# Reordering the start-up chain of the attention kernel: first-image normalisation shift moved between engines, first low-part split, first score tile interleaved

A Trainium2 kernel in raw Bass, reviewed for correctness before it was run.

## The reference

~~~python
import numpy as np
import jax
import jax.numpy as jnp
def _softmax(x, axis=-1):
    return jax.nn.softmax(x, axis=axis)
def _gelu(x):
    return jax.nn.gelu(x, approximate=True)
def _silu(x):
    return jax.nn.silu(x)
def _sigmoid(x):
    return jax.nn.sigmoid(x)
def _layernorm(x, axis=-1, eps=1e-05):
    m = jnp.mean(x, axis=axis, keepdims=True)
    v = jnp.var(x, axis=axis, keepdims=True)
    return (x - m) / jnp.sqrt(v + eps)
def _scatter_add(tgt, idx, src, axis=0):
    return tgt.at[idx].add(src)
def _segment_sum(src, seg, n):
    return jax.ops.segment_sum(src, seg, n)
kernel_name = 'mk_conv_seq_d1_conv_nchw256_r2_f9725c'
def setup_inputs(seed: int=0):
    np.random.seed(seed)
    _w = jnp.asarray
    def _rec_inputs():
        import jax
        import jax.numpy as jnp
        _gk = jax.random.key(seed)
        x = -0.0002928 + 1 * jax.random.normal(jax.random.fold_in(_gk, 1), (4, 128, 32, 32), jnp.float32)
        return x
    x = _rec_inputs()
    def _L0_conv_setup():
        import jax, jax.numpy as jnp
        import numpy as np
        DIM = 128
        GROUPS = 32
        EPS = 1e-06
        key = jax.random.key(seed)
        ks = jax.random.split(key, 7)
        B, C, H, W = (4, DIM, 32, 32)
        s = 1.0 / np.sqrt(C)
        return {'x': jax.random.normal(ks[0], (B, C, H, W), dtype=jnp.float32), 'gamma': jnp.ones((C,), dtype=jnp.float32), 'beta': jnp.zeros((C,), dtype=jnp.float32), 'w_qkv': jax.random.normal(ks[1], (3 * C, C), dtype=jnp.float32) * s, 'b_qkv': jnp.zeros((3 * C,), dtype=jnp.float32), 'w_proj': jax.random.normal(ks[2], (C, C), dtype=jnp.float32) * s, 'b_proj': jnp.zeros((C,), dtype=jnp.float32)}
    _L0_conv_all = _L0_conv_setup()
    _L0_conv_in = {k: v for k, v in _L0_conv_all.items() if k in ('gamma', 'beta', 'w_qkv', 'b_qkv', 'w_proj', 'b_proj')}
    del _L0_conv_all
    return {'x': x, 'L0_conv_gamma': _L0_conv_in['gamma'], 'L0_conv_beta': _L0_conv_in['beta'], 'L0_conv_w_qkv': _L0_conv_in['w_qkv'], 'L0_conv_b_qkv': _L0_conv_in['b_qkv'], 'L0_conv_w_proj': _L0_conv_in['w_proj'], 'L0_conv_b_proj': _L0_conv_in['b_proj']}
def reference(x, L0_conv_gamma, L0_conv_beta, L0_conv_w_qkv, L0_conv_b_qkv, L0_conv_w_proj, L0_conv_b_proj):
    import jax
    import jax.numpy as jnp
    def _L0_conv_ref(x, gamma, beta, w_qkv, b_qkv, w_proj, b_proj):
        import jax, jax.numpy as jnp
        import numpy as np
        DIM = 128
        GROUPS = 32
        EPS = 1e-06
        B, C, H, W = x.shape
        N = H * W
        scale = jnp.asarray(C, x.dtype) ** 0.5
        h = x.reshape(B, GROUPS, C // GROUPS, N)
        mu = h.mean(axis=(2, 3), keepdims=True)
        var = h.var(axis=(2, 3), keepdims=True)
        h = (h - mu) * jax.lax.rsqrt(var + EPS)
        h = h.reshape(B, C, N) * gamma[None, :, None] + beta[None, :, None]
        qkv = jnp.einsum('oc,bcn->bon', w_qkv, h) + b_qkv[None, :, None]
        qkv = qkv.reshape(B, 3, C, N)
        q = qkv[:, 0].transpose(0, 2, 1)
        k = qkv[:, 1].transpose(0, 2, 1)
        v = qkv[:, 2].transpose(0, 2, 1)
        attn = jnp.einsum('bqc,bkc->bqk', q, k) / scale
        attn = jax.nn.softmax(attn, axis=-1)
        out = jnp.einsum('bqk,bkc->bqc', attn, v)
        out = out.transpose(0, 2, 1)
        out = jnp.einsum('oc,bcn->bon', w_proj, out) + b_proj[None, :, None]
        return x + out.reshape(B, C, H, W)
    def _gn(v, G=32, eps=1e-05):
        B_, C_, H_, W_ = v.shape
        g = v.reshape(B_, G, C_ // G, H_, W_)
        m = jnp.mean(g, axis=(2, 3, 4), keepdims=True)
        s = jnp.var(g, axis=(2, 3, 4), keepdims=True)
        return ((g - m) / jnp.sqrt(s + eps)).reshape(v.shape)
    def _ln_c(v, eps=1e-06):
        m = jnp.mean(v, axis=1, keepdims=True)
        s = jnp.var(v, axis=1, keepdims=True)
        return (v - m) / jnp.sqrt(s + eps)
    def _ln_t(v, eps=1e-05):
        m = jnp.mean(v, axis=-1, keepdims=True)
        s = jnp.var(v, axis=-1, keepdims=True)
        return (v - m) / jnp.sqrt(s + eps)
    def _to_tokens(v):
        B_, C_, H_, W_ = v.shape
        return v.reshape(B_, C_, H_ * W_).transpose(0, 2, 1)
    def _from_tokens(t, like):
        B_, C_, H_, W_ = like.shape
        return t.transpose(0, 2, 1).reshape(B_, C_, H_, W_)
    x = _L0_conv_ref(x, L0_conv_gamma, L0_conv_beta, L0_conv_w_qkv, L0_conv_b_qkv, L0_conv_w_proj, L0_conv_b_proj)
    return x
_drawn_inputs = setup_inputs
def setup_inputs(seed=0):
    import zlib
    import numpy as np
    out = dict(_drawn_inputs(seed))
    spreads = {'L0_conv_gamma': (1.0, 0.2),
     'L0_conv_beta': (0.0, 0.1),
     'L0_conv_b_qkv': (0.0, 0.1),
     'L0_conv_b_proj': (0.0, 0.1)}
    factors = {}
    for name, (base, spread) in spreads.items():
        noise = np.random.default_rng([zlib.crc32(name.encode()), seed]).standard_normal(out[name].shape)
        drawn = base * np.exp(spread * noise) if base else spread * noise
        out[name] = jnp.asarray(drawn.astype(out[name].dtype))
    for name, factor in factors.items():
        out[name] = (out[name] * factor).astype(out[name].dtype)
    return out
~~~

## The kernel before

This version passed the check below.

Parts that the change does not touch are left out, as marked.

~~~python
from contextlib import ExitStack
import math
import concourse.bass as bass
from concourse import mybir
ALU = mybir.AluOpType
ACT = mybir.ActivationFunctionType
F32 = mybir.dt.float32
BF16 = mybir.dt.bfloat16
F16 = mybir.dt.float16
U32 = mybir.dt.uint32
AX_X = mybir.AxisListType.X
P = 128
B = 4
N = 1024
GROUP = 4
EPS = 1e-6
HALF = 512
TILES = N // P
CT = HALF // P
G = B * TILES
SLOTS = 2
RING = 4
PT_RING = 6
LAG = 4
LAST = G - 1
LATE = G - 4
Z_BOUND = math.sqrt(GROUP * N)
T_MAX = 2.0
C_PER_A = P * Z_BOUND
V_MAX = 4.0
FIRST_WARM = 6
SECOND_WARM = 3
THIRD_WARM = 3
WARM_UP = 6
KEEP_WARM = 4
TINY = 1e-30
G_TINY = 1e-12
LOG2_P = 10
def attention_block(nc, x, gamma, beta, w_qkv, b_qkv, w_proj, b_proj, out):
    x_d = x.rearrange("b c h w -> b c (h w)")
    out_d = out.rearrange("b c h w -> b c (h w)")
    col = lambda v: v.rearrange("(c a) -> c a", a=1)
    with ExitStack() as ctx:
        def sb(name, shape, dt=F32):
            return ctx.enter_context(nc.sbuf_tensor(name, shape, dt))
        def pb(name, shape, dt=F32):
            return ctx.enter_context(nc.psum_tensor(name, shape, dt))
        def sem(name):
            return ctx.enter_context(nc.semaphore(name))
        x_sb = sb("x_sb", [P, B * N])
        wqkv_sb = sb("wqkv_sb", [P, 3, P])
        wp_sb = sb("wp_sb", [P, P])
        gamma_c = sb("gamma_c", [P, 1])
# ... lines 54 to 56 left out
        g_inv = sb("g_inv", [P, 1])
        gs = sb("gs", [P, 1])
        s2 = sb("s2", [P, 1])
        esc_s = sb("esc_s", [P, 2])
# ... lines 61 to 66 left out
        onesb = sb("onesb", [P, P], BF16)
        a_diag = sb("a_diag", [P, P], BF16)
        w_diag = sb("w_diag", [P, P], BF16)
        warm = sb("warm", [P, HALF], F16)
        zero32 = sb("zero32", [P, P])
        group_avg = sb("group_avg", [P, P])
        group_sum = sb("group_sum", [P, P // GROUP])
        minus_half = sb("minus_half", [P, 1])
        wpT = sb("wpT", [P, P])
        a_raw = sb("a_raw", [P, P])
        w_raw = sb("w_raw", [P, P])
        c_raw = sb("c_raw", [P, 1])
        c_abs = sb("c_abs", [P, 1])
        nmr = sb("nmr", [P, 2])
        w_n = sb("w_n", [P, P])
        ct = sb("ct", [P, 1])
        bo = sb("bo", [P, 1])
        a_rowmax = sb("a_rowmax", [P, 1])
        a_max = sb("a_max", [P, 4])
        w_max = sb("w_max", [P, 4])
        a_inv = sb("a_inv", [P, 1])
        w_inv = sb("w_inv", [P, 1])
        a_hi = sb("a_hi", [P, P], F16)
        a_lo = sb("a_lo", [P, P], F16)
        w_hi = sb("w_hi", [P, P], F16)
# ... lines 92 to 98 left out
        var_in = sb("var_in", [P, B])
        neg_mean = sb("neg_mean", [P, B])
        var_eps = sb("var_eps", [P, B])
        rstd = sb("rstd", [P, B])
        rg = sb("rg", [P, B])
        z32 = sb("z32", [P, N])
# ... lines 105 to 143 left out
        consts = sem("consts")
        const_dve = sem("const_dve")
        const_warm = sem("const_warm")
        half_ready = sem("half_ready")
        a_psum = sem("a_psum")
        c_psum = sem("c_psum")
        wpT_psum = sem("wpT_psum")
        w_psum = sem("w_psum")
        bo_psum = sem("bo_psum")
        araw_ready = sem("araw_ready")
        esc_ready = sem("esc_ready")
        bo_ready = sem("bo_ready")
        ct_ready = sem("ct_ready")
        amax_row = sem("amax_row")
        adiag_ready = sem("adiag_ready")
        wdiag_ready = sem("wdiag_ready")
        amax_psum = sem("amax_psum")
        wmax_psum = sem("wmax_psum")
        craw_ready = sem("craw_ready")
        cabs_ready = sem("cabs_ready")
        nmr_ready = sem("nmr_ready")
        wn_ready = sem("wn_ready")
        amax_ready = sem("amax_ready")
        amax_all = sem("amax_all")
        amax_safe = sem("amax_safe")
        ainv_ready = sem("ainv_ready")
        ahi_ready = sem("ahi_ready")
        a_ready = sem("a_ready")
        wpT_ready = sem("wpT_ready")
        wraw_ready = sem("wraw_ready")
        wmax_ready = sem("wmax_ready")
        wmax_all = sem("wmax_all")
        wmax_safe = sem("wmax_safe")
        winv_ready = sem("winv_ready")
# ... lines 178 to 181 left out
        mean_psum = sem("mean_psum")
        dev_ready = sem("dev_ready")
        var_ready = sem("var_ready")
        var_psum = sem("var_psum")
        mean_ready = sem("mean_ready")
        vareps_ready = sem("vareps_ready")
        rstd_ready = sem("rstd_ready")
        rg_ready = sem("rg_ready")
        z_ready = sem("z_ready")
        zhi_ready = sem("zhi_ready")
        zlo_ready = sem("zlo_ready")
        z_second = sem("z_second")
        t_psum = sem("t_psum")
        thi_ready = sem("thi_ready")
        tlo_ready = sem("tlo_ready")
        v_psum = sem("v_psum")
        vhi_ready = sem("vhi_ready")
        vlo_ready = sem("vlo_ready")
        scores_ready = sem("scores_ready")
        max_ready = sem("max_ready")
        bias_ready = sem("bias_ready")
        exp_ready = sem("exp_ready")
        phi_ready = sem("phi_ready")
        plo_ready = sem("plo_ready")
        hi_transposed = [sem(f"hi_transposed{i}") for i in range(RING)]
# ... lines 207 to 227 left out
        def z_part(b, half):
            return b * 2 + half if b else 1
        def t_part(b, half):
            return b * 2 + half + 2
        def wait(eng, s, value):
# ... lines 233 to 241 left out
        def _(sp):
            w_d = w_qkv.rearrange("(t o) c -> o t c", t=3)
            for half in range(2):
                cols = slice(half * HALF, (half + 1) * HALF)
                sp.dma_start(x_sb[:, cols], x_d[0, :, cols]).then_inc(x_first[half], 16)
            sp.dma_start(wqkv_sb[:, 0:2], w_d[:, 0:2]).then_inc(wqk_loaded, 16)
            sp.dma_start(wp_sb[:], w_proj).then_inc(wp_loaded, 16)
            sp.dma_start(wqkv_sb[:, 2], w_d[:, 2]).then_inc(wv_loaded, 16)
            sp.dma_start(bv_c[:], col(b_qkv[2 * P:3 * P])).then_inc(o_loaded, 16)
            sp.dma_start(bp_c[:], col(b_proj)).then_inc(o_loaded, 16)
# ... lines 252 to 269 left out
        def _(pool):
# ... lines 271 to 274 left out
            def power(b):
                pool.wait_ge(vareps_ready, b + 1)
                nc.gpsimd.tensor_tensor(rstd[:, b:b + 1], var_eps[:, b:b + 1], minus_half[:], ALU.pow
                                        ).then_inc(rstd_ready, 1)
                pool.wait_ge(rstd_ready, b + 1)
                pool.wait_ge(gs_ready, 1)
                nc.gpsimd.tensor_tensor(rg[:, b:b + 1], rstd[:, b:b + 1], gs[:], ALU.mult).then_inc(rg_ready, 1)
            def shift(b):
                pool.wait_ge(rg_ready, b + 1)
                pool.wait_ge(mean_ready, b + 1)
                nc.gpsimd.tensor_tensor(nmr[:, b:b + 1], neg_mean[:, b:b + 1], rg[:, b:b + 1], ALU.mult
                                        ).then_inc(nmr_ready, 1)
            def normalise(b, half):
                pool.wait_ge(rg_ready, b + 1)
                pool.wait_ge(zlo_ready, b * 2)
                cols = slice(half * HALF, (half + 1) * HALF)
                nc.gpsimd.tensor_scalar(z32[:, cols], x_sb[:, b * N + half * HALF:b * N + (half + 1) * HALF],
                                        neg_mean[:, b:b + 1], rg[:, b:b + 1], ALU.add, ALU.mult
                                        ).then_inc(z_ready, 1)
            def z_high(b, half):
                cols = slice(half * HALF, (half + 1) * HALF)
                pool.wait_ge(z_ready, z_part(b, half))
                nc.gpsimd.tensor_copy(z_hi[:, b * N + half * HALF:b * N + (half + 1) * HALF], z32[:, cols]
                                      ).then_inc(zhi_ready, 1)
            def z_low(b, half):
                to = slice(b * N + half * HALF, b * N + (half + 1) * HALF)
                pool.wait_ge(z_ready, z_part(b, half))
                pool.wait_ge(zhi_ready, b * 2 + half + 1)
                nc.gpsimd.tensor_tensor(z_lo[:, to], z32[:, half * HALF:(half + 1) * HALF], z_hi[:, to],
                                        ALU.subtract).then_inc(zlo_ready, 1)
            def p_low(g):
                pool.wait_ge(phi_ready, g + 1)
                wait(pool, lo_transposed[g % RING], 16 * (g // RING))
                nc.gpsimd.tensor_tensor(p_hl[:, g % RING, 1], probs[:, g % RING], p_hl[:, g % RING, 0],
                                        ALU.subtract).then_inc(plo_ready, 1)
            pool.wait_ge(ginv_ready, 1)
            nc.gpsimd.tensor_tensor(gs[:], gamma_c[:], g_inv[:], ALU.mult).then_inc(gs_ready, 1)
            pool.wait_ge(half_ready, 1)
            power(0)
            shift(0)
            nc.gpsimd.tensor_scalar(z32[:, HALF:N], x_sb[:, HALF:N], neg_mean[:, 0:1], rg[:, 0:1],
                                    ALU.add, ALU.mult).then_inc(z_second, 1)
            pool.wait_ge(gmax_safe, 1)
            nc.gpsimd.tensor_tensor(s2[:], g_max[:, 1:2], g_max[:, 1:2], ALU.mult).then_inc(s2_ready, 1)
            pool.wait_ge(s2_ready, 1)
            nc.gpsimd.tensor_scalar(esc_s[:, 0:1], s2[:], 1.0 / math.sqrt(P), None, ALU.mult).then_inc(escs_ready, 1)
            nc.gpsimd.tensor_scalar(esc_s[:, 1:2], s2[:], -1.0 / math.sqrt(P), None, ALU.mult
                                    ).then_inc(escs_ready, 1)
            pool.wait_ge(wmax_ready, 1)
            nc.gpsimd.tensor_scalar(w_diag[:], ident32[:], w_max[:, 0:1], None, ALU.mult).then_inc(wdiag_ready, 1)
            pool.wait_ge(winv_ready, 1)
            pool.wait_ge(wraw_ready, 1)
# ... lines 327 to 330 left out
            pool.wait_ge(whi_ready, 1)
            nc.gpsimd.tensor_tensor(w_lo[:], w_n[:], w_hi[:], ALU.subtract).then_inc(w_ready, 1)
            for g in range(G):
                b, s = divmod(g, TILES)
# ... lines 335 to 338 left out
                if g == 1:
                    power(1)
                    shift(1)
                if g in (3, 4):
                    normalise(1, g - 3)
                    z_low(1, g - 3)
                if s == 7 and b + 2 < B:
                    power(b + 2)
                    normalise(b + 2, 0)
                if b >= 1 and b + 1 < B:
                    if s == 0:
                        normalise(b + 1, 1)
                    if s in (1, 3):
                        z_high(b + 1, s // 2)
                    if s in (2, 4):
                        z_low(b + 1, s // 2 - 1)
        @block.scalar
        def _(act):
            act.dma_start(gamma_c[:], col(gamma)).then_inc(gcol_loaded, 16)
            act.dma_start(bq_c[:], col(b_qkv[0:P])).then_inc(c_loaded, 16)
            act.dma_start(beta_c[:], col(beta)).then_inc(c_loaded, 16)
            def z_high(b, half):
                act.wait_ge(nmr_ready, b + 1)
                cols = slice(b * N + half * HALF, b * N + (half + 1) * HALF)
                nc.scalar.activation(z_hi[:, cols], x_sb[:, cols], ACT.Identity, bias=nmr[:, b:b + 1],
                                     scale=rg[:, b:b + 1]).then_inc(zhi_ready, 1)
            def t_high(b, half):
                act.wait_ge(t_psum, t_part(b, half))
                first = P if b == 0 and half == 0 else 0
                nc.scalar.activation(t_hi[:, b * N + half * HALF + first:b * N + (half + 1) * HALF],
                                     misc[:, half, first:HALF], ACT.Identity, bias=ct[:]).then_inc(thi_ready, 1)
            def v_high(b, half):
                act.wait_ge(v_psum, b * 2 + half + 1)
                nc.scalar.activation(v_hi[:, b * N + half * HALF:b * N + (half + 1) * HALF], misc[:, half],
                                     ACT.Copy).then_inc(vhi_ready, 1)
            def exponentials(g):
                if g == 0:
                    act.wait_ge(esc_ready, 2)
                act.wait_ge(bias_ready, g + 1)
                wait(act, plo_ready, g - RING + 1)
                nc.scalar.activation(probs[:, g % RING], scores[:, g % SLOTS], ACT.Exp, bias=exp_bias[:, g:g + 1],
                                     scale=esc[:], accum_out=row_sum[:, g:g + 1]).then_inc(exp_ready, 1)
            def p_high(g):
                act.wait_ge(exp_ready, g + 1)
                wait(act, hi_transposed[g % RING], 16 * (g // RING))
                nc.scalar.activation(p_hl[:, g % RING, 0], probs[:, g % RING], ACT.Copy).then_inc(phi_ready, 1)
            act.wait_ge(a_psum, 1)
            nc.scalar.activation(a_raw[:], scores[:, 0, 0:P], ACT.Copy).then_inc(araw_ready, 1)
            act.wait_ge(wpT_psum, 1)
            nc.scalar.activation(wpT[:], scores[:, 1, HALF + P:HALF + 2 * P], ACT.Copy).then_inc(wpT_ready, 1)
            z_high(0, 0)
            act.wait_ge(ainv_ready, 1)
            act.wait_ge(araw_ready, 1)
            nc.scalar.activation(a_hi[:], a_raw[:], ACT.Copy, scale=a_inv[:]).then_inc(ahi_ready, 1)
            z_high(0, 1)
            act.wait_ge(craw_ready, 1)
            nc.scalar.activation(ct[:], c_raw[:], ACT.Copy, scale=a_inv[:]).then_inc(ct_ready, 1)
            act.wait_ge(w_psum, 1)
            nc.scalar.activation(w_raw[:], o_ps[:, 0, P:2 * P], ACT.Copy).then_inc(wraw_ready, 1)
            act.wait_ge(t_psum, 1)
            act.wait_ge(ct_ready, 1)
            nc.scalar.activation(t_hi[:, 0:P], misc[:, 1, 0:P], ACT.Identity, bias=ct[:]).then_inc(thi_ready, 1)
            t_high(0, 0)
            act.wait_ge(amax_safe, 1)
            act.wait_ge(escs_ready, 2)
            nc.scalar.activation(neg_esc[:], a_max[:, 2:3], ACT.Copy, scale=esc_s[:, 1:2]).then_inc(esc_ready, 1)
            nc.scalar.activation(esc[:], a_max[:, 2:3], ACT.Copy, scale=esc_s[:, 0:1]).then_inc(esc_ready, 1)
            t_high(0, 1)
            for g in range(G):
# ... lines 408 to 410 left out
                done = g - LAG - 3
                if done >= 0 and done % 2 == 0:
                    store(act, done, 2)
                if g == 1:
# ... lines 415 to 422 left out
            def late_sums(pair):
                act.wait_ge(spread_psum, pair * 2 + 2)
                nc.scalar.activation(late_rinv[:, pair * 2:pair * 2 + 2], misc[:, 0, pair * 2 * P:(pair * 2 + 2) * P],
                                     ACT.Copy).then_inc(spread_ready, 1)
            late_sums(0)
            act.wait_ge(lo_turned, 2)
            act.wait_ge(lo_moved, 1)
            act.wait_ge(pv_ready, LAST - PT_RING)
            nc.scalar.activation(ptT[:, (LAST - 1) % PT_RING, 1].rearrange("p k q -> p (k q)"),
                                 turned_half(LAST - 1, 1), ACT.Copy).then_inc(lo_moved, 1)
            act.wait_ge(hi_turned, 2)
            act.wait_ge(pv_ready, LAST - PT_RING + 1)
            act.wait_ge(hi_moved, 1)
            nc.scalar.activation(ptT[:, LAST % PT_RING, 0].rearrange("p k q -> p (k q)"), turned_half(LAST, 0), ACT.Copy
                                 ).then_inc(hi_moved, 1)
            late_sums(1)
        @block.vector
        def _(dve):
# ... lines 441 to 451 left out
            nc.vector.memset(minus_half[:], -0.5).then_inc(half_ready, 1)
            nc.vector.memset(ones16[:], 1.0).then_inc(const_dve, 1)
            nc.vector.memset(warm[:], 0.0).then_inc(const_warm, 1)
            nc.vector.memset(onesb[:], 1.0).then_inc(const_dve, 1)
            dve.wait_ge(consts, 1)
            nc.vector.tensor_reduce(group_sum[:], ident32[:].rearrange("p (g j) -> p g j", j=GROUP),
                                    AX_X, ALU.add).then_inc(const_dve, 1)
            dve.wait_ge(const_dve, 3)
            nc.vector.tensor_scalar(group_avg[:].rearrange("p (g j) -> p g j", j=GROUP),
                                    group_sum[:].unsqueeze(2).broadcast_to([P, P // GROUP, GROUP]),
                                    1.0 / GROUP, None, ALU.mult).then_inc(const_dve, 1)
            nc.vector.tensor_copy(ident16[:], ident32[:]).then_inc(ident16_ready, 1)
            dve.wait_ge(gcol_loaded, 16)
            nc.vector.tensor_scalar(g_diag[:], ident32[:], gamma_c[:], None, ALU.mult).then_inc(gdiag_ready, 1)
            def group_mean(b):
                dve.wait_ge(mean_psum, b + 1)
                dve.wait_ge(chan_ready, b + 1)
                nc.vector.tensor_scalar(dev[:, b:b + 1], chan_mv[:, b, 0:1], stat(b, 0), None, ALU.subtract
                                        ).then_inc(dev_ready, 1)
                nc.vector.tensor_scalar(neg_mean[:, b:b + 1], stat(b, 0), -1.0, None, ALU.mult
                                        ).then_inc(mean_ready, 1)
                dve.wait_ge(dev_ready, b + 1)
                nc.vector.tensor_scalar(var_in[:, b:b + 1], dev[:, b:b + 1], dev[:, b:b + 1], chan_mv[:, b, 1:2],
                                        ALU.mult, ALU.add).then_inc(var_ready, 1)
            def group_var(b):
                dve.wait_ge(var_psum, b + 1)
                nc.vector.tensor_scalar(var_eps[:, b:b + 1], stat(b, 1), EPS, None, ALU.add
                                        ).then_inc(vareps_ready, 1)
            def t_low(b, half):
                dve.wait_ge(thi_ready, t_part(b, half))
                first = P if b == 0 and half == 0 else 0
                cols = slice(b * N + half * HALF + first, b * N + (half + 1) * HALF)
                nc.vector.scalar_tensor_tensor(out=t_lo[:, cols], in0=misc[:, half, first:HALF], scalar=ct[:],
                                               in1=t_hi[:, cols], op0=ALU.add, op1=ALU.subtract
                                               ).then_inc(tlo_ready, 1)
            def v_low(b, half):
                dve.wait_ge(vhi_ready, b * 2 + half + 1)
# ... lines 489 to 491 left out
            def maxima(g):
                dve.wait_ge(scores_ready, g + 1)
                nc.vector.tensor_reduce(row_max[:, g:g + 1], scores[:, g % SLOTS], AX_X, ALU.max
                                        ).then_inc(max_ready, 1)
# ... lines 496 to 520 left out
            def add_input(g):
                if g < LATE:
                    dve.wait_ge(turned, g + 1)
                    channels = o_ps[:, g % 2, P:2 * P]
                else:
                    dve.wait_ge(oT_ready, g + 1)
                    channels = oT_sb[:, g % 2]
                cols = slice(g * P, (g + 1) * P)
                nc.vector.scalar_tensor_tensor(out=out_sb[:, cols], in0=channels, scalar=bo[:],
                                               in1=x_sb[:, cols], op0=ALU.add, op1=ALU.add).then_inc(out_ready, 1)
            channel_stats(0, 0)
            channel_stats(0, 1)
            dve.wait_ge(gmax_psum, 1)
            nc.vector.tensor_reduce(g_max[:, 0:1], scores[:, 1, HALF:HALF + P], AX_X, ALU.max,
                                    apply_absolute_value=True).then_inc(gmax_all, 1)
            group_mean(0)
            dve.wait_ge(gmax_all, 1)
            nc.vector.tensor_scalar(g_max[:, 1:2], g_max[:, 0:1], G_TINY, None, ALU.max).then_inc(gmax_safe, 1)
            dve.wait_ge(gmax_safe, 1)
            nc.vector.reciprocal(g_inv[:], g_max[:, 1:2]).then_inc(ginv_ready, 1)
            dve.wait_ge(araw_ready, 1)
            nc.vector.tensor_reduce(a_rowmax[:], a_raw[:], AX_X, ALU.max, apply_absolute_value=True
                                    ).then_inc(amax_row, 1)
            group_var(0)
            dve.wait_ge(c_psum, 1)
            dve.wait_ge(ginv_ready, 1)
            nc.vector.tensor_scalar(c_raw[:], scores[:, 0, HALF:HALF + 1], g_inv[:], None, ALU.mult
                                    ).then_inc(craw_ready, 1)
            dve.wait_ge(craw_ready, 1)
            nc.vector.tensor_reduce(c_abs[:], c_raw[:], AX_X, ALU.max, apply_absolute_value=True
                                    ).then_inc(cabs_ready, 1)
            dve.wait_ge(cabs_ready, 1)
            dve.wait_ge(amax_row, 1)
            nc.vector.scalar_tensor_tensor(out=a_max[:, 0:1], in0=c_abs[:], scalar=1.0 / C_PER_A, in1=a_rowmax[:],
                                           op0=ALU.mult, op1=ALU.max).then_inc(amax_ready, 1)
            dve.wait_ge(amax_ready, 1)
            nc.vector.tensor_scalar(a_diag[:], ident32[:], a_max[:, 0:1], None, ALU.mult).then_inc(adiag_ready, 1)
            dve.wait_ge(rg_ready, 1)
            dve.wait_ge(mean_ready, 1)
            nc.vector.tensor_scalar(z32[:, 0:HALF], x_sb[:, 0:HALF], neg_mean[:, 0:1], rg[:, 0:1],
                                    ALU.add, ALU.mult).then_inc(z_ready, 1)
            dve.wait_ge(amax_psum, 1)
            nc.vector.tensor_reduce(a_max[:, 1:2], o_ps[:, 1, 0:P], AX_X, ALU.max).then_inc(amax_all, 1)
            dve.wait_ge(amax_all, 1)
            nc.vector.tensor_scalar(a_max[:, 2:3], a_max[:, 1:2], 1.0 / T_MAX, TINY, ALU.mult, ALU.max
                                    ).then_inc(amax_safe, 1)
            dve.wait_ge(amax_safe, 1)
            nc.vector.reciprocal(a_inv[:], a_max[:, 2:3]).then_inc(ainv_ready, 1)
            dve.wait_ge(z_ready, 1)
            dve.wait_ge(zhi_ready, 1)
            nc.vector.tensor_tensor(z_lo[:, 0:HALF], z32[:, 0:HALF], z_hi[:, 0:HALF], ALU.subtract
                                    ).then_inc(zlo_ready, 1)
            dve.wait_ge(ahi_ready, 1)
            nc.vector.scalar_tensor_tensor(out=a_lo[:], in0=a_raw[:], scalar=a_inv[:], in1=a_hi[:],
                                           op0=ALU.mult, op1=ALU.subtract).then_inc(a_ready, 1)
            dve.wait_ge(z_second, 1)
            dve.wait_ge(zhi_ready, 2)
            nc.vector.tensor_tensor(z_lo[:, HALF:N], z32[:, HALF:N], z_hi[:, HALF:N], ALU.subtract
                                    ).then_inc(zlo_ready, 1)
            dve.wait_ge(thi_ready, 1)
            nc.vector.scalar_tensor_tensor(out=t_lo[:, 0:P], in0=misc[:, 1, 0:P], scalar=ct[:], in1=t_hi[:, 0:P],
                                           op0=ALU.add, op1=ALU.subtract).then_inc(tlo_ready, 1)
            dve.wait_ge(wraw_ready, 1)
            nc.vector.tensor_reduce(w_max[:, 0:1], w_raw[:], AX_X, ALU.max, apply_absolute_value=True
                                    ).then_inc(wmax_ready, 1)
            t_low(0, 0)
            for g in range(G):
                b, s = divmod(g, TILES)
# ... lines 589 to 591 left out
                if done >= 1:
                    add_input(done - 1)
                if s == 1 and b >= 1:
                    t_low(b, 1)
                if s in (2, 3) and b >= 1:
                    v_low(b, s - 2)
                if s in (4, 5) and 1 <= b < B - 2:
                    channel_stats(b + 2, s - 4)
                if s == 6 and b + 2 < B:
# ... lines 601 to 655 left out
        def _(pe):
            def group_mean(b):
                pe.wait_ge(chan_ready, b + 1)
                nc.tensor.matmul(stat(b, 0), group_avg[:], chan_mv[:, b, 0:1], start=True, stop=True
                                 ).then_inc(mean_psum, 1)
            def group_var(b):
                pe.wait_ge(var_ready, b + 1)
                nc.tensor.matmul(stat(b, 1), group_avg[:], var_in[:, b:b + 1], start=True, stop=True
                                 ).then_inc(var_psum, 1)
            def t_products(b, half):
                pe.wait_ge(zlo_ready, b * 2 + half + 1)
                if b == 0 and half == 1:
                    pe.wait_ge(tlo_ready, 1)
                first = P if b == 0 and half == 0 else 0
                cols = slice(b * N + half * HALF + first, b * N + (half + 1) * HALF)
                dst = misc[:, half, first:HALF]
                nc.tensor.matmul(dst, a_hi[:], z_hi[:, cols], start=True, stop=False)
                nc.tensor.matmul(dst, a_hi[:], z_lo[:, cols], start=False, stop=False)
                nc.tensor.matmul(dst, a_lo[:], z_hi[:, cols], start=False, stop=True).then_inc(t_psum, 1)
            def v_products(b, half):
                for k in range(CT):
                    first = b * N + (half * CT + k) * P
                    cols = slice(first, first + P)
                    dst = misc[:, half, k * P:(k + 1) * P]
                    nc.tensor.matmul(dst, z_hi[:, cols], w_hi[:], start=True, stop=False)
                    nc.tensor.matmul(dst, z_hi[:, cols], w_lo[:], start=False, stop=False)
                    last = nc.tensor.matmul(dst, z_lo[:, cols], w_hi[:], start=False, stop=True)
                last.then_inc(v_psum, 1)
            def score_tile(g):
                b, s = divmod(g, TILES)
                if s == 0:
                    pe.wait_ge(thi_ready, t_part(b, 0) if b else 1)
                else:
                    pe.wait_ge(tlo_ready, t_part(b, s // CT))
                wait(pe, exp_ready, g - SLOTS + 1)
                if s == 0:
                    pe.wait_ge(zlo_ready, b * 2 + 2 if b else 1)
                rows = slice(g * P, (g + 1) * P)
                for half in range(2):
                    if g == 0 and half == 1:
                        pe.wait_ge(zlo_ready, 2)
                    cols = slice(b * N + half * HALF, b * N + (half + 1) * HALF)
                    dst = scores[:, g % SLOTS, half * HALF:(half + 1) * HALF]
                    nc.tensor.matmul(dst, t_hi[:, rows], z_hi[:, cols], start=True, stop=False)
                    nc.tensor.matmul(dst, t_hi[:, rows], z_lo[:, cols], start=False, stop=False)
                    if s == 0 and half == 0:
                        pe.wait_ge(tlo_ready, t_part(b, 0) if b else 1)
                    last = nc.tensor.matmul(dst, t_lo[:, rows], z_hi[:, cols], start=False, stop=True)
                last.then_inc(scores_ready, 1)
            def values(g):
                b = g // TILES
                if g < LAST - 1:
                    pe.wait_ge(hi_transposed[g % RING], 16 * (g // RING + 1))
                else:
                    pe.wait_ge(hi_moved, g - LAST + 2)
                if g < LATE + 2:
                    wait(pe, out_ready, g - 1)
                else:
                    pe.wait_ge(oT_ready, g - 1)
                def product(weights, v, start, stop):
                    a, b = (v, weights) if g >= LATE else (weights, v)
                    return nc.tensor.matmul(dst, a, b, start=start, stop=stop)
                dst = o_ps[:, g % 2, 0:P]
                for k in range(TILES):
                    if g % TILES == 0 and k % CT == 0:
                        pe.wait_ge(vlo_ready, b * 2 + k // CT + 1)
                    keys = slice(b * N + k * P, b * N + (k + 1) * P)
                    hi = ptT[:, g % PT_RING, 0, k]
                    product(hi, v_hi[:, keys], k == 0, False)
                    product(hi, v_lo[:, keys], False, False)
                if g < LAST - 2:
# ... lines 727 to 742 left out
            def spread(g):
                pe.wait_ge(rinv_ready, g + 1)
                nc.tensor.matmul(misc[:, 0, (g - LATE) * P:(g - LATE + 1) * P], rinv[:, g:g + 1].broadcast_to([P, P]),
                                 w_ident[:], start=True, stop=True).then_inc(spread_psum, 1)
            def warm_up(count):
                for _ in range(count):
                    nc.tensor.matmul(scores[:, 1, 0:HALF], ones16[:], warm[:], start=True, stop=True)
            pe.wait_ge(const_warm, 1)
            pe.wait_ge(const_dve, 1)
            warm_up(FIRST_WARM)
            pe.wait_ge(const_dve, 2)
            pe.wait_ge(gdiag_ready, 1)
            nc.tensor.matmul(scores[:, 1, HALF:HALF + P], onesb[:], g_diag[:], start=True, stop=True
                             ).then_inc(gmax_psum, 1)
            warm_up(SECOND_WARM)
            pe.wait_ge(wqk_loaded, 16)
            pe.wait_ge(c_loaded, 32)
            nc.tensor.matmul(scores[:, 0, HALF:HALF + 1], wqkv_sb[:, 1], bq_c[:], start=True, stop=False)
            pe.wait_ge(const_dve, 4)
            group_mean(0)
            nc.tensor.matmul(scores[:, 0, 0:P], wqkv_sb[:, 0], wqkv_sb[:, 1], start=True, stop=True
                             ).then_inc(a_psum, 1)
            group_var(0)
            pe.wait_ge(araw_ready, 1)
            nc.tensor.matmul(scores[:, 0, HALF:HALF + 1], a_raw[:], beta_c[:], start=False, stop=True
                             ).then_inc(c_psum, 1)
            pe.wait_ge(consts, 1)
            pe.wait_ge(wp_loaded, 16)
            pe.wait_ge(gmax_all, 1)
            nc.tensor.transpose(scores[:, 1, HALF + P:HALF + 2 * P], wp_sb[:], ident32[:]).then_inc(wpT_psum, 1)
            warm_up(THIRD_WARM)
            pe.wait_ge(adiag_ready, 1)
            nc.tensor.matmul(o_ps[:, 1, 0:P], onesb[:], a_diag[:], start=True, stop=True).then_inc(amax_psum, 1)
            pe.wait_ge(wpT_ready, 1)
            pe.wait_ge(wv_loaded, 16)
            nc.tensor.matmul(o_ps[:, 0, P:2 * P], wqkv_sb[:, 2], wpT[:], start=True, stop=True).then_inc(w_psum, 1)
            warm_up(WARM_UP)
            pe.wait_ge(zlo_ready, 1)
            pe.wait_ge(a_ready, 1)
            nc.tensor.matmul(misc[:, 1, 0:P], a_hi[:], z_hi[:, 0:P], start=True, stop=False)
            nc.tensor.matmul(misc[:, 1, 0:P], a_hi[:], z_lo[:, 0:P], start=False, stop=False)
            nc.tensor.matmul(misc[:, 1, 0:P], a_lo[:], z_hi[:, 0:P], start=False, stop=True).then_inc(t_psum, 1)
            t_products(0, 0)
            for g in range(G):
                b, s = divmod(g, TILES)
                score_tile(g)
                if g == TILES - 2:
                    pe.wait_ge(vlo_ready, 1)
                    group_mean(2)
                if g == 0:
                    pe.wait_ge(wdiag_ready, 1)
                    nc.tensor.matmul(o_ps[:, 1, 2 * P:3 * P], onesb[:], w_diag[:], start=True, stop=True
                                     ).then_inc(wmax_psum, 1)
                    t_products(0, 1)
                if g == 1:
                    pe.wait_ge(wraw_ready, 1)
                    pe.wait_ge(o_loaded, 32)
                    nc.tensor.matmul(o_ps[:, 0, 0:1], w_raw[:], beta_c[:], start=True, stop=False)
                    nc.tensor.matmul(o_ps[:, 0, 0:1], wpT[:], bv_c[:], start=False, stop=True).then_inc(bo_psum, 1)
                if g >= LAG:
                    if g == LAG + 1:
# ... lines 804 to 807 left out
                if g == 2:
                    pe.wait_ge(w_ready, 1)
                    for half in range(2):
                        pe.wait_ge(tlo_ready, t_part(0, half))
                        v_products(0, half)
                if s in (0, 1) and b >= 1:
                    pe.wait_ge(tlo_ready, t_part(b, s))
                    v_products(b, s)
                if g == 3:
# ... lines 817 to 827 left out
                if s == 6 and b + 1 < B:
                    pe.wait_ge(mean_ready, min(b + 3, B))
                    pe.wait_ge(vlo_ready, b * 2 + 1)
                    t_products(b + 1, 0)
# ... lines 832 to 852 left out
_INS = ['x', 'L0_conv_gamma', 'L0_conv_beta', 'L0_conv_w_qkv', 'L0_conv_b_qkv', 'L0_conv_w_proj', 'L0_conv_b_proj']
_OUT = ((4, 128, 32, 32), 'float32')
def kernel(**inputs):
# ... lines 856 to 861 left out
    for name in _INS:
        a = _np.ascontiguousarray(inputs[name])
        arrays[f"in_{name}_dram"] = a
        args.append(nc.dram_tensor(f"in_{name}_dram", a.shape, _mybir.dt.from_np(a.dtype), kind="ExternalInput").ap())
    shape, dtype = _OUT
    out = nc.dram_tensor("out_0_dram", shape, _mybir.dt.from_np(_np.dtype(dtype)), kind="ExternalOutput").ap()
# ... lines 868 to 871 left out
~~~

## The change

The change shortens the serial chain ahead of the first score tile. ScalarE now forms the first image's bias as `neg_mean * gs * rstd`, so GpSimd can go from `power(0)` straight to the second half of `z32`. VectorE produces the first 128 columns of `z_lo` ahead of the rest, and PE runs `group_mean(0)` and the `a_psum` product before the bias column. The first score tile alternates between its two halves so that each operand is used as soon as it exists.

~~~diff
--- before.py
+++ after.py
@@ -30,9 +30,9 @@
 V_MAX = 4.0
 FIRST_WARM = 6
 SECOND_WARM = 3
 THIRD_WARM = 3
-WARM_UP = 6
+WARM_UP = 4
 KEEP_WARM = 4
 TINY = 1e-30
 G_TINY = 1e-12
 LOG2_P = 10
@@ -75,8 +75,9 @@
         wpT = sb("wpT", [P, P])
         a_raw = sb("a_raw", [P, P])
         w_raw = sb("w_raw", [P, P])
         c_raw = sb("c_raw", [P, 1])
+        neg_gs = sb("neg_gs", [P, 1])
         c_abs = sb("c_abs", [P, 1])
         nmr = sb("nmr", [P, 2])
         w_n = sb("w_n", [P, P])
         ct = sb("ct", [P, 1])
@@ -161,8 +162,9 @@
         wmax_psum = sem("wmax_psum")
         craw_ready = sem("craw_ready")
         cabs_ready = sem("cabs_ready")
         nmr_ready = sem("nmr_ready")
+        neggs_ready = sem("neggs_ready")
         wn_ready = sem("wn_ready")
         amax_ready = sem("amax_ready")
         amax_all = sem("amax_all")
         amax_safe = sem("amax_safe")
@@ -190,8 +192,9 @@
         z_ready = sem("z_ready")
         zhi_ready = sem("zhi_ready")
         zlo_ready = sem("zlo_ready")
         z_second = sem("z_second")
+        zlo_first = sem("zlo_first")
         t_psum = sem("t_psum")
         thi_ready = sem("thi_ready")
         tlo_ready = sem("tlo_ready")
         v_psum = sem("v_psum")
@@ -310,9 +313,8 @@
             pool.wait_ge(ginv_ready, 1)
             nc.gpsimd.tensor_tensor(gs[:], gamma_c[:], g_inv[:], ALU.mult).then_inc(gs_ready, 1)
             pool.wait_ge(half_ready, 1)
             power(0)
-            shift(0)
             nc.gpsimd.tensor_scalar(z32[:, HALF:N], x_sb[:, HALF:N], neg_mean[:, 0:1], rg[:, 0:1],
                                     ALU.add, ALU.mult).then_inc(z_second, 1)
             pool.wait_ge(gmax_safe, 1)
             nc.gpsimd.tensor_tensor(s2[:], g_max[:, 1:2], g_max[:, 1:2], ALU.mult).then_inc(s2_ready, 1)
@@ -358,8 +360,9 @@
             act.dma_start(bq_c[:], col(b_qkv[0:P])).then_inc(c_loaded, 16)
             act.dma_start(beta_c[:], col(beta)).then_inc(c_loaded, 16)
             def z_high(b, half):
                 act.wait_ge(nmr_ready, b + 1)
+                act.wait_ge(rg_ready, b + 1)
                 cols = slice(b * N + half * HALF, b * N + (half + 1) * HALF)
                 nc.scalar.activation(z_hi[:, cols], x_sb[:, cols], ACT.Identity, bias=nmr[:, b:b + 1],
                                      scale=rg[:, b:b + 1]).then_inc(zhi_ready, 1)
             def t_high(b, half):
@@ -385,8 +388,14 @@
             act.wait_ge(a_psum, 1)
             nc.scalar.activation(a_raw[:], scores[:, 0, 0:P], ACT.Copy).then_inc(araw_ready, 1)
             act.wait_ge(wpT_psum, 1)
             nc.scalar.activation(wpT[:], scores[:, 1, HALF + P:HALF + 2 * P], ACT.Copy).then_inc(wpT_ready, 1)
+            act.wait_ge(gs_ready, 1)
+            act.wait_ge(mean_ready, 1)
+            nc.scalar.activation(neg_gs[:], neg_mean[:, 0:1], ACT.Copy, scale=gs[:]).then_inc(neggs_ready, 1)
+            act.wait_ge(neggs_ready, 1)
+            act.wait_ge(rstd_ready, 1)
+            nc.scalar.activation(nmr[:, 0:1], neg_gs[:], ACT.Copy, scale=rstd[:, 0:1]).then_inc(nmr_ready, 1)
             z_high(0, 0)
             act.wait_ge(ainv_ready, 1)
             act.wait_ge(araw_ready, 1)
             nc.scalar.activation(a_hi[:], a_raw[:], ACT.Copy, scale=a_inv[:]).then_inc(ahi_ready, 1)
@@ -537,12 +546,12 @@
             dve.wait_ge(gmax_all, 1)
             nc.vector.tensor_scalar(g_max[:, 1:2], g_max[:, 0:1], G_TINY, None, ALU.max).then_inc(gmax_safe, 1)
             dve.wait_ge(gmax_safe, 1)
             nc.vector.reciprocal(g_inv[:], g_max[:, 1:2]).then_inc(ginv_ready, 1)
+            group_var(0)
             dve.wait_ge(araw_ready, 1)
             nc.vector.tensor_reduce(a_rowmax[:], a_raw[:], AX_X, ALU.max, apply_absolute_value=True
                                     ).then_inc(amax_row, 1)
-            group_var(0)
             dve.wait_ge(c_psum, 1)
             dve.wait_ge(ginv_ready, 1)
             nc.vector.tensor_scalar(c_raw[:], scores[:, 0, HALF:HALF + 1], g_inv[:], None, ALU.mult
                                     ).then_inc(craw_ready, 1)
@@ -567,13 +576,14 @@
             dve.wait_ge(amax_safe, 1)
             nc.vector.reciprocal(a_inv[:], a_max[:, 2:3]).then_inc(ainv_ready, 1)
             dve.wait_ge(z_ready, 1)
             dve.wait_ge(zhi_ready, 1)
-            nc.vector.tensor_tensor(z_lo[:, 0:HALF], z32[:, 0:HALF], z_hi[:, 0:HALF], ALU.subtract
-                                    ).then_inc(zlo_ready, 1)
+            nc.vector.tensor_tensor(z_lo[:, 0:P], z32[:, 0:P], z_hi[:, 0:P], ALU.subtract).then_inc(zlo_first, 1)
             dve.wait_ge(ahi_ready, 1)
             nc.vector.scalar_tensor_tensor(out=a_lo[:], in0=a_raw[:], scalar=a_inv[:], in1=a_hi[:],
                                            op0=ALU.mult, op1=ALU.subtract).then_inc(a_ready, 1)
+            nc.vector.tensor_tensor(z_lo[:, P:HALF], z32[:, P:HALF], z_hi[:, P:HALF], ALU.subtract
+                                    ).then_inc(zlo_ready, 1)
             dve.wait_ge(z_second, 1)
             dve.wait_ge(zhi_ready, 2)
             nc.vector.tensor_tensor(z_lo[:, HALF:N], z32[:, HALF:N], z_hi[:, HALF:N], ALU.subtract
                                     ).then_inc(zlo_ready, 1)
@@ -680,8 +690,20 @@
                     nc.tensor.matmul(dst, z_hi[:, cols], w_hi[:], start=True, stop=False)
                     nc.tensor.matmul(dst, z_hi[:, cols], w_lo[:], start=False, stop=False)
                     last = nc.tensor.matmul(dst, z_lo[:, cols], w_hi[:], start=False, stop=True)
                 last.then_inc(v_psum, 1)
+            def first_scores():
+                left, right = (scores[:, 0, half * HALF:(half + 1) * HALF] for half in range(2))
+                nc.tensor.matmul(left, t_hi[:, 0:P], z_hi[:, 0:HALF], start=True, stop=False)
+                nc.tensor.matmul(left, t_hi[:, 0:P], z_lo[:, 0:HALF], start=False, stop=False)
+                pe.wait_ge(zhi_ready, 2)
+                nc.tensor.matmul(right, t_hi[:, 0:P], z_hi[:, HALF:N], start=True, stop=False)
+                pe.wait_ge(tlo_ready, 1)
+                nc.tensor.matmul(left, t_lo[:, 0:P], z_hi[:, 0:HALF], start=False, stop=True)
+                pe.wait_ge(zlo_ready, 2)
+                nc.tensor.matmul(right, t_hi[:, 0:P], z_lo[:, HALF:N], start=False, stop=False)
+                nc.tensor.matmul(right, t_lo[:, 0:P], z_hi[:, HALF:N], start=False, stop=True
+                                 ).then_inc(scores_ready, 1)
             def score_tile(g):
                 b, s = divmod(g, TILES)
                 if s == 0:
                     pe.wait_ge(thi_ready, t_part(b, 0) if b else 1)
@@ -690,17 +712,18 @@
                 wait(pe, exp_ready, g - SLOTS + 1)
                 if s == 0:
                     pe.wait_ge(zlo_ready, b * 2 + 2 if b else 1)
                 rows = slice(g * P, (g + 1) * P)
+                if g == 0:
+                    first_scores()
+                    return
                 for half in range(2):
-                    if g == 0 and half == 1:
-                        pe.wait_ge(zlo_ready, 2)
                     cols = slice(b * N + half * HALF, b * N + (half + 1) * HALF)
                     dst = scores[:, g % SLOTS, half * HALF:(half + 1) * HALF]
                     nc.tensor.matmul(dst, t_hi[:, rows], z_hi[:, cols], start=True, stop=False)
                     nc.tensor.matmul(dst, t_hi[:, rows], z_lo[:, cols], start=False, stop=False)
                     if s == 0 and half == 0:
-                        pe.wait_ge(tlo_ready, t_part(b, 0) if b else 1)
+                        pe.wait_ge(tlo_ready, t_part(b, 0))
                     last = nc.tensor.matmul(dst, t_lo[:, rows], z_hi[:, cols], start=False, stop=True)
                 last.then_inc(scores_ready, 1)
             def values(g):
                 b = g // TILES
@@ -754,15 +777,15 @@
             pe.wait_ge(gdiag_ready, 1)
             nc.tensor.matmul(scores[:, 1, HALF:HALF + P], onesb[:], g_diag[:], start=True, stop=True
                              ).then_inc(gmax_psum, 1)
             warm_up(SECOND_WARM)
+            pe.wait_ge(const_dve, 4)
+            group_mean(0)
             pe.wait_ge(wqk_loaded, 16)
+            nc.tensor.matmul(scores[:, 0, 0:P], wqkv_sb[:, 0], wqkv_sb[:, 1], start=True, stop=True
+                             ).then_inc(a_psum, 1)
             pe.wait_ge(c_loaded, 32)
             nc.tensor.matmul(scores[:, 0, HALF:HALF + 1], wqkv_sb[:, 1], bq_c[:], start=True, stop=False)
-            pe.wait_ge(const_dve, 4)
-            group_mean(0)
-            nc.tensor.matmul(scores[:, 0, 0:P], wqkv_sb[:, 0], wqkv_sb[:, 1], start=True, stop=True
-                             ).then_inc(a_psum, 1)
             group_var(0)
             pe.wait_ge(araw_ready, 1)
             nc.tensor.matmul(scores[:, 0, HALF:HALF + 1], a_raw[:], beta_c[:], start=False, stop=True
                              ).then_inc(c_psum, 1)
@@ -776,9 +799,9 @@
             pe.wait_ge(wpT_ready, 1)
             pe.wait_ge(wv_loaded, 16)
             nc.tensor.matmul(o_ps[:, 0, P:2 * P], wqkv_sb[:, 2], wpT[:], start=True, stop=True).then_inc(w_psum, 1)
             warm_up(WARM_UP)
-            pe.wait_ge(zlo_ready, 1)
+            pe.wait_ge(zlo_first, 1)
             pe.wait_ge(a_ready, 1)
             nc.tensor.matmul(misc[:, 1, 0:P], a_hi[:], z_hi[:, 0:P], start=True, stop=False)
             nc.tensor.matmul(misc[:, 1, 0:P], a_hi[:], z_lo[:, 0:P], start=False, stop=False)
             nc.tensor.matmul(misc[:, 1, 0:P], a_lo[:], z_hi[:, 0:P], start=False, stop=True).then_inc(t_psum, 1)
~~~

## The check

The check is the build for the chip, then a run in the instruction-level simulator with its race detector on. The run must end, and the outputs must be finite and agree with the reference within bounds. The ways it can end:

A. it passes
B. a data race: two accesses to the same memory (SBUF, PSUM or DRAM) that nothing orders, a PSUM bank conflict among them
C. a semaphore race: a wait that different increments can meet, or an increment or clear that is not ordered with a wait and can change what the wait sees
D. deadlock or hang: instructions wait on each other for ever, whether the build finds the cycle, the simulator stops, or the run times out
E. NaN or inf turns up in an output or on the way
F. wrong values: finite, but they differ from the reference by more than the check allows
G. a read of memory that was never written or still holds another tile's data, or an access out of bounds
H. the build refuses the kernel: no space, an operand or instruction that the hardware rules do not allow, or a check of the builder such as low-precision accumulation
I. the chip stops the program with an error

## The review, before the run

**GpSimd after `power(0)` (least trusted).** The old order was `power(0)`, `shift(0)`, then the `z32[:, HALF:N]` instruction. `shift(0)` opened with `pool.wait_ge(rg_ready, b + 1)` and `pool.wait_ge(mean_ready, b + 1)`. Those two waits also covered the next instruction, which reads `neg_mean[:, 0:1]` and `rg[:, 0:1]`. The change deletes the whole call.

- `rg`: the last instruction of `power(0)` writes `rg[:, 0:1]` and increments `rg_ready`. The next Pool instruction reads `rg[:, 0:1]` as a pointer scalar, and no wait stands between them. The waits left in `power(0)` are on `vareps_ready`, `rstd_ready` and `gs_ready`. All three come before the `rg` write, so none covers its completion.
- Program order is not enough here. The Trainium skill's "GPSIMD Engine Reference" says an instruction's completion gates only what waits on its semaphore and does not hold back the next Pool instruction. Its measured stale read crosses cores, whereas `rg` stays in its own partitions, so this is the one softening argument.
- The kernel guards this same pattern everywhere else visible. `power` waits on `rstd_ready` before reading `rstd`, `normalise` waits on `rg_ready`, and the `esc_s` instructions wait on `s2_ready`. The new ScalarE code waits on `neggs_ready` before reading its own `neg_gs`. The unguarded read is the exception.
- `neg_mean`: its direct wait is gone too. `vareps_ready` comes from a later VectorE instruction, after the `var_ready` and `var_psum` round trip, so this read is covered in practice.

**ScalarE bias.** `neg_gs` waits on `gs_ready` and `mean_ready`; `nmr[:, 0:1]` waits on `neggs_ready` and `rstd_ready`. `z_high` waits on `nmr_ready` and now on `rg_ready`. Safe.

**`nmr_ready` with two producers.** ScalarE gives 1 and Pool's `shift(1)` gives 2. Pool reaches `shift(1)` only after `wraw_ready`, which ScalarE raises after passing its own wait for 1. No wrong increment can meet that wait.

**`z_lo` split.** `zlo_first` covers columns 0 to 127, and `zlo_ready` still counts 1 and 2 for image 0. PE waits `zlo_first` and `a_ready` before the first t product. `t_products(0, 0)` waits `zlo_ready` 1, so `z_lo[:, 0:HALF]` is complete before the scores. Pool's later overwrite of `z32` in `normalise(1, 0)` waits `zlo_ready` 2 and sits behind score tiles. Safe.

**`first_scores`.** Left is `scores[:, 0, 0:512]` and right is `scores[:, 0, 512:1024]`: 2 KiB each, separate banks. Interleaving the two groups therefore does not clear either one's written bits. Each has one `start=True` and one `stop=True`, with all three products present. Operands are guarded: `zhi_ready` 2 for right `z_hi`, `tlo_ready` 1 for `t_lo`, `zlo_ready` 2 for right `z_lo`, and `thi_ready` 1 from `score_tile`. The single `scores_ready` increment is on the last matmul. Earlier readers of these banks (`a_raw`, `c_raw`) are ordered through `araw_ready` and `adiag_ready`.

**PE and VectorE reorder.** The `a_psum` product is in bank 0 and the open bias group in bank 1. `group_var(0)` still lies between the two bias matmuls, as before, so no new clear enters that group. VectorE's earlier `group_var(0)` waits `var_psum`, and PE's `group_var(0)` waits `var_ready` from VectorE's earlier `group_mean(0)`. There is no cycle. `araw_ready` depends on neither the new ScalarE chain nor `rg`.

**Numerics and space.** `neg_mean * gs * rstd` rounds differently from `neg_mean * rg`, but `z_lo` is `z32 - z_hi` and absorbs that. One extra `[P, 1]` tensor and two semaphores are small. `WARM_UP` changes only filler matmuls.

The open read of `rg` is the only suspicion that no line closes. A race detector that requires same-engine completion waits, as the rest of the kernel implies, should report it before any value is compared.

A 0.09, B 0.85, C 0.02, D 0.01, E 0.01, F 0.01, G 0.005, H 0.004, I 0.001

Forecast: B

## The result

The version failed with a data race.

~~~text
RaceCondition: Single-core race (core 0)
READ(rg) without proper synchronization with prior op WRITE(rg) which is Pool instruction #10, but this READ is only synchronized with Pool instructions through #9.
Prior Instruction I-228 :  PL TensorTensor wait:S[gs_ready]>=1 out=[dt.float32@rg_set:[[4, 128], [1, 1]]] in=[dt.float32@rstd_set:[[4, 128], [1, 1]], dt.float32@gs_set:[[1, 128], [1, 1]]] op=AluOpType.mult  update:S[rg_ready]++1
Current Instruction I-229 :  PL TensorScalarPtr out=[dt.float32@z32_set+512:[[1024, 128], [1, 512]]] in=[dt.float32@x_sb_set+512:[[4096, 128], [1, 512]], dt.float32@neg_mean_set:[[4, 128], [1, 1]], dt.float32@rg_set:[[4, 128], [1, 1]]] op0=AluOpType.add reverse0=False op1=AluOpType.mult reverse1=False apply_transpose=False is_tensor_scalar_addr=False is_scalar_tensor_tensor=False is_tensor_tensor_scan=False negate_second_output=False  update:S[z_second]++1
~~~

## The repair

A later version passed the same check. Against the failing version:

~~~diff
--- before.py
+++ after.py
@@ -308,18 +308,20 @@
             def p_low(g):
                 pool.wait_ge(phi_ready, g + 1)
                 wait(pool, lo_transposed[g % RING], 16 * (g // RING))
                 nc.gpsimd.tensor_tensor(p_hl[:, g % RING, 1], probs[:, g % RING], p_hl[:, g % RING, 0],
                                         ALU.subtract).then_inc(plo_ready, 1)
             pool.wait_ge(ginv_ready, 1)
             nc.gpsimd.tensor_tensor(gs[:], gamma_c[:], g_inv[:], ALU.mult).then_inc(gs_ready, 1)
             pool.wait_ge(half_ready, 1)
             power(0)
+            pool.wait_ge(rg_ready, 1)
+            pool.wait_ge(mean_ready, 1)
             nc.gpsimd.tensor_scalar(z32[:, HALF:N], x_sb[:, HALF:N], neg_mean[:, 0:1], rg[:, 0:1],
                                     ALU.add, ALU.mult).then_inc(z_second, 1)
             pool.wait_ge(gmax_safe, 1)
             nc.gpsimd.tensor_tensor(s2[:], g_max[:, 1:2], g_max[:, 1:2], ALU.mult).then_inc(s2_ready, 1)
             pool.wait_ge(s2_ready, 1)
             nc.gpsimd.tensor_scalar(esc_s[:, 0:1], s2[:], 1.0 / math.sqrt(P), None, ALU.mult).then_inc(escs_ready, 1)
             nc.gpsimd.tensor_scalar(esc_s[:, 1:2], s2[:], -1.0 / math.sqrt(P), None, ALU.mult
                                     ).then_inc(escs_ready, 1)
             pool.wait_ge(wmax_ready, 1)
~~~

## Why

**The fault.** Before the change, Pool ran `power(0)`, `shift(0)` and then the `z32[:, HALF:N]` instruction. `shift(0)` wrote `nmr`, but it also began with two waits:

`pool.wait_ge(rg_ready, b + 1)`
`pool.wait_ge(mean_ready, b + 1)`

Those waits stood ahead of everything after them on the Pool queue, so they also protected the `z32[:, HALF:N]` instruction. That instruction has no waits of its own. The change moved the first image's `nmr` computation to ScalarE and deleted the whole `shift(0)` call. The waits went with it, although a second reader depended on them.

**How the message arises.** The last instruction of `power(0)` is `nc.gpsimd.tensor_tensor(rg[:, b:b + 1], rstd[:, b:b + 1], gs[:], ALU.mult).then_inc(rg_ready, 1)`. This is I-228, Pool instruction #10. The next instruction is I-229, `nc.gpsimd.tensor_scalar(z32[:, HALF:N], ..., neg_mean[:, 0:1], rg[:, 0:1], ...)`. The two are numbered consecutively, and I-229 is printed without any wait.

In the printed code, the waits Pool had passed by then are on `half_ready`, `vareps_ready`, `rstd_ready` and `gs_ready`, besides the earlier `ginv_ready`. The newest Pool result among these is `rstd`, written by the instruction just before the `rg` multiply. This agrees with "only synchronized with Pool instructions through #9". Pool does not wait for the increment that #10 itself makes before it issues I-229 (the waits on `rg_ready` in ScalarE and VectorE order their own reads, not this one), so the detector reports READ(rg) against WRITE(rg). Being on one engine in program order does not count as ordering here.

**The repair.** `pool.wait_ge(rg_ready, 1)` removes the reported race. At that point the first increment of `rg_ready` can come only from the `rg` multiply of `power(0)`. Passing the wait therefore means that write has completed. This is a cure: it puts a real order between writer and reader and hides nothing from the checker. It cannot deadlock, because the increment comes from the instruction just ahead on the same queue.

`pool.wait_ge(mean_ready, 1)` is not needed for the message shown. It restores the direct guard on `neg_mean`. VectorE writes `neg_mean` in `group_mean(0)`, before the `var_eps` instruction whose `vareps_ready` Pool has already awaited. The report names `rg` only.

The rest of the change is untouched by the repair, and the later version passed. The ScalarE bias, the `zlo_first` split, `first_scores` and the PE reorder are therefore not faults under this check.

**Not settled.** No run has the `rg_ready` wait alone, so whether the `mean_ready` wait is required is open (not run). The failing run also does not show what values would have come out had it continued.

## On a chip

Harm on a chip is not settled. The Trainium skill's "GPSIMD Engine Reference" says that consecutive Pool instructions are not held back by completion, and reports stale reads for partitions written by a different core. Here each core reads the `rg` partitions it wrote itself, a case the page does not report as measured; it says a core starts the next instruction as soon as it finishes its share of the one before. A stale scale is therefore neither shown nor ruled out.

## The review in hindsight

The review was right and named the exact pair of instructions. The deciding step was treating the deleted `shift(0)` as two waits as well as an `nmr` computation: "Those two waits also covered the next instruction, which reads `neg_mean[:, 0:1]` and `rg[:, 0:1]`." It then listed the waits left in `power(0)` and found that all of them precede the `rg` write. The tool's "through #9" agrees with that.

It also used the file's own habit as evidence. `power` waits on `rstd_ready` before reading `rstd`, and the `esc_s` instructions wait on `s2_ready`, both on the engine that wrote the value. That made it reasonable to expect the detector to demand a completion wait on one engine.

It separated `neg_mean` from `rg` and called the former covered through `vareps_ready`. The report is consistent with that, since it names `rg` only, but the repair restores both waits, so no run tests the claim.

## What to carry to other kernels

When a call or helper is deleted or moved to another engine, list the waits inside it and find every later instruction on the old engine that relied on them. Then re-check each operand of the instruction that now follows directly, pointer scalars included, against a wait or an explicit drain that covers its writer's completion. A wait that precedes the write proves nothing about the write's completion, and program order on GpSimd did not satisfy the detector even for two adjacent instructions.
